# A change to a kernel

A Trainium2 kernel in raw Bass. Each change is traced through the code before it is run; then its result is given, and at the end why.

## The inputs

From the reference program:

~~~python
kernel_name = 'mk_vit_tower_postln_d1_tok_img256_r4_67c5bc'
~~~

The reference program's inputs, by name, type and shape:

~~~text
x: float32 [64, 64, 64, 64]
L0_tok_ln_q_w: float32 [64]
L0_tok_ln_q_b: float32 [64]
L0_tok_Wq: float32 [64, 64]
L0_tok_ln_kv_w: float32 [64]
L0_tok_ln_kv_b: float32 [64]
L0_tok_Wkv: float32 [128, 64]
L0_tok_proj_w: float32 [64, 64]
L0_tok_proj_b: float32 [64]
L0_attn_a: float32 [64]
L0_attn_W_B: float32 [64, 64]
L0_attn_b_B: float32 [64]
L0_attn_W_C: float32 [64, 64]
L0_attn_b_C: float32 [64]
L0_attn_W_D: float32 [64, 64]
L0_attn_b_D: float32 [64]
L0_ffn_sW1: float32 [64, 64]
L0_ffn_sb1: float32 [64]
L0_ffn_sW2: float32 [64, 128]
L0_ffn_sb2: float32 [128]
L0_ffn_sW3: float32 [128, 64]
L0_ffn_sb3: float32 [64]
L0_ffn_eW1: float32 [4, 64, 128]
L0_ffn_eb1: float32 [4, 128]
L0_ffn_eW2: float32 [4, 128, 64]
L0_ffn_eb2: float32 [4, 64]
L0_ffn_eW3: float32 [4, 64, 64]
L0_ffn_eb3: float32 [4, 64]
L0_ffn_gW: float32 [64, 4]
L0_ffn_gb: float32 [4]
~~~

## The kernel

This version passes the check below. Parts that the changes do not touch are left out, as marked.

~~~python
from contextlib import ExitStack
import numpy as np
import concourse.bass as bass
from concourse import mybir
ALU = mybir.AluOpType
ACT = mybir.ActivationFunctionType
AX = mybir.AxisListType
F32 = mybir.dt.float32
F32R = mybir.dt.float32r
P = 128
B, C, H, W = 64, 64, 64, 64
S = 4
N_PIX = S * S
HEADS = 8
D = C // HEADS
HW = (H // S) * (W // S)
PAIRS = B // 2
UNITS = PAIRS
PX = H * W
PT = HW // 2
CH = 512
NC = PX // 2 // CH
G32 = HW // 8
E = 4
NF = 4
DT = 1.0 / HW
L = 16
NCK = HW // L
EPS = 1e-5
ITERS = PAIRS // 2
G = 2 * HW // P
K_ONES, K_CEN, K_EYE, K_IND, K_AVG, K_UP, K_EPS, K_SEL, K_END = 0, 128, 256, 384, 448, 512, 528, 529, 1041
V_LNQW, V_LNQB, V_LNKW, V_LNKB, V_PROJB, V_A, V_BB, V_BC, V_BD, N_VEC = range(10)
T_RAW, T_PROJ, T_VEC, T_END = 0, 384, 512, 512 + N_VEC
R_SSM, R_EW1, R_SW1, R_B3, R_SW2, R_GW, R_SW3, R_EW2, R_EW3, R_GB, R_EB, R_CC, R_END = (
    0, 384, 896, 1088, 1216, 1344, 1376, 1440, 1696, 1824, 1828, 1837, 1901)
# ... lines 37 to 42 stand in the diff
HS = HP // L
N_PIECE = HP // CH
Q = HS // 2
N_BLOCK, STEPS = 4, L // 4
STORE = 16
VALUE_ORDER = (0, 2, 1, 3)
N_PRE = 4
N_SUM = N_PIX - N_PRE
N_RES = 4
def shape_constants():
    k = np.zeros((P, K_END), np.float32)
    blocks = np.kron(np.eye(2), np.ones((C, C))) / C
    k[:, K_ONES:K_CEN] = blocks
    k[:, K_CEN:K_EYE] = np.eye(P) - blocks
    k[:, K_EYE:K_IND] = np.eye(P)
    for b in range(2):
        for p in range(P):
            k[p, K_IND + 32 * b + b + 2 * (p // D)] = 1.0
            at = K_AVG + 32 * b + 2 * HEADS * b + p // C
            k[p, at:at + 2 * HEADS:2] = 1.0 / C
    for e in range(E):
        for f in range(E):
            k[:, K_UP + E * e + f] = float(f >= e)
    k[:, K_EPS] = EPS
    for m in range(2):
        for q in range(2):
            for h in range(2):
                for at in (0, LOW):
                    cols = K_SEL + (2 * q + m) * P + C * h
                    k[at + E * m + 2 * q + h, cols:cols + C] = 1.0
    return k
def build(nc, t):
    ctx = ExitStack()
    with ctx:
        def sb(name, *shape):
            return ctx.enter_context(nc.sbuf_tensor("sb_" + name, list(shape), F32))
        def sem(name):
            return ctx.enter_context(nc.semaphore(name))
        ring = [ctx.enter_context(nc.psum_tensor(f"ring{i}", [P, 2, CH], F32)) for i in range(2)]
        qp = ctx.enter_context(nc.psum_tensor("qp", [P, 2, CH], F32))
        bank_sq = ctx.enter_context(nc.psum_tensor("bank_sq", [P, CH], F32))
        bank_ms = ctx.enter_context(nc.psum_tensor("bank_ms", [P, CH], F32))
        banks = [ring[0][:, 0], ring[0][:, 1], ring[1][:, 0], ring[1][:, 1], qp[:, 0], qp[:, 1], bank_sq[:, :], bank_ms[:, :]]
        arena = sb("arena", P, NF * PX)
        hT = sb("hT", P, PAIRS * HW)
        const = sb("const", P, K_END)
        xsq = sb("xsq", P, PX)
        prodk = sb("prodk", P, NC, 2, CH)
        wbc = sb("wbc", P, NC, 2, CH)
        sum16 = sb("sum16", P, 2 * PT)
        means = sb("means", P, NF, 2, 2 * PT)
        qbuf = sb("qbuf", P, 2, 2, PT)
        qstat = sb("qstat", P, 2, PT)
        qrstd = sb("qrstd", P, 2, PT)
        qraw = sb("qraw", P, 2, PT)
        vstat = sb("vstat", P, CH)
        rstd = sb("rstd", P, CH)
        score = sb("score", P, CH)
        wgt = sb("wgt", P, CH)
        smx = sb("smx", P, G32)
        ssm = sb("ssm", P, G32)
        srz = sb("srz", P, G32)
        tok_w = sb("tok_w", P, T_END)
        scaled = prodk[:, 0, 0, 0:3 * P]
        wqkv = sb("wqkv", P, 3, P)
        bqkv = sb("bqkv", P, 4)
        rest_w = sb("rest_w", P, R_END)
        sv = sb("sv", P, N_SV)
        cz = sb("cz", P, L + 1, 2)
        cv = sb("cv", P, L + 1, 2)
        cacc = sb("cacc", P, 2, L // 2, 2)
        far = sb("far", P, 2, 3, 2)
        with (nc.sbuf_tensor("sb_prodv", [P, 2, N_PIX, PT], F32) as prodv,
# ... lines 116 to 122 stand in the diff
        projw = tok_w[:, T_PROJ:T_VEC]
        vecs = tok_w[:, T_VEC:T_END]
        wssm = rest_w[:, R_SSM:R_EW1].rearrange("p (a n) -> p a n", a=3)
        ew1 = rest_w[:, R_EW1:R_SW1].rearrange("p (e n) -> p e n", e=E)
        sw1 = rest_w[:, R_SW1:R_SW1 + P]
        b3 = rest_w[:, R_B3:R_SW2]
        sw2 = rest_w[:, R_SW2:R_GW]
        gw = rest_w[:, R_GW:R_SW3]
        sw3 = rest_w[:, R_SW3:R_EW2]
        ew2 = rest_w[:, R_EW2:R_EW3].rearrange("p (e n) -> p e n", e=E)
        ew3 = rest_w[:, R_EW3:R_GB].rearrange("p (q n) -> p q n", q=2)
        gbias = rest_w[:, R_GB:R_EB]
        ebias = rest_w[:, R_EB:R_CC]
        out_mat = rest_w[:, R_CC:R_END]
        def vec(n):
            return vecs[:, n:n + 1]
        ones64 = const[:, K_ONES:K_CEN]
        centre = const[:, K_CEN:K_EYE]
        eye = const[:, K_EYE:K_IND]
        eps = const[:, K_EPS:K_EPS + 1]
        one = const[:, K_UP + E - 1:K_UP + E]
        def ind(b):
            return const[:, K_IND + 32 * b:K_IND + 32 * b + 32]
        def avg(b):
            return const[:, K_AVG + 32 * b:K_AVG + 32 * b + 32]
        def image_block(w, i):
            return w[C * i:C * i + C, C * i:C * i + C]
        x = arena[:, :].rearrange("p (m b c n) -> p m b c n", m=NF, b=2, c=NC)
        const_in = sem("const_in")
        tok_in = sem("tok_in")
        select_in = sem("select_in")
        rest_in = sem("rest_in")
        coefs = sem("coefs")
        x_in = [sem(f"x_in{m}") for m in range(NF)]
        x_first_half = sem("x_first_half")
        first_sums = sem("first_sums")
# ... lines 159 to 208 left out
        centred_mm = sem("centred_mm")
        centred_squared = sem("centred_squared")
        norm_variance_mm = sem("norm_variance_mm")
        norm_log_ready = sem("norm_log_ready")
        norm_rstd_ready = sem("norm_rstd_ready")
        normed_ready = sem("normed_ready")
        logits_mm = sem("logits_mm")
        logits_copied = sem("logits_copied")
        logits_turned = sem("logits_turned")
        logits_biased = sem("logits_biased")
        logits_max = sem("logits_max")
        logits_shifted = sem("logits_shifted")
        logits_exp = sem("logits_exp")
        logits_sum = sem("logits_sum")
        logits_inverse = sem("logits_inverse")
        gates_ready = sem("gates_ready")
        gates_compared = sem("gates_compared")
        ties_found = sem("ties_found")
        ties_counted = sem("ties_counted")
        wins_ready = sem("wins_ready")
        rank_ready = sem("rank_ready")
        gate_max = sem("gate_max")
        gates_shifted = sem("gates_shifted")
        gates_exp = sem("gates_exp")
        picked = sem("picked")
        picked_sum = sem("picked_sum")
        picked_inverse = sem("picked_inverse")
        routing_ready = sem("routing_ready")
        routing_turned = sem("routing_turned")
        ring_mm = sem("ring_mm")
        taken = [sem(f"taken{r}") for r in range(6)]
        sum_mm = sem("sum_mm")
        sum_taken = sem("sum_taken")
        weights_rounded = sem("weights_rounded")
        weights_split = sem("weights_split")
        squares_high = sem("squares_high")
# ... lines 245 to 250 stand in the diff
        out_square_sum = sem("out_square_sum")
        out_log_ready = sem("out_log_ready")
        out_rstd_ready = sem("out_rstd_ready")
        out_ready = sem("out_ready")
        stored = [sem(f"stored{i}") for i in range(2)]
        def count(value):
            return max(value, 0) if isinstance(value, int) else value
        def pipeline(eng, step, total):
            lead, tail = NF, NF
            for n in range(lead):
                step(n, n % NF)
            with eng.Fori(1, (total - tail) // NF) as k:
                for m in range(NF):
                    step(k * NF + m, m)
            for n in range(total - tail, total):
                step(n, n % NF)
        def drive_bank(h, b, i):
            return banks[6 - 2 * h * b + i]
        carried = 2 + 6 * 4
        mix = arena[:, HP:]
        pos = [0]
        def cut(n):
            a = mix[:, pos[0]:pos[0] + n]
            pos[0] += n
            return a
        h2 = cut(3 * CH).rearrange("p (i n) -> p i n", i=3)
        sq3 = cut(CH)
        ln3 = cut(CH)
        h1s = cut(CH)
        h1e = prodk[:, :, :, :].rearrange("p e m n -> p m e n")
        h2s = cut(4 * CH).rearrange("p (i m n) -> p i m n", i=2, m=2)
        h2e = cut(4 * CH).rearrange("p (m q n) -> p m q n", m=2, q=2)
        h2w = cut(4 * CH).rearrange("p (m q n) -> p m q n", m=2, q=2)
        ysum = cut(CH)
        ysq = cut(CH)
        out_t = cut(2 * CH).rearrange("p (i a n) -> p i a n", i=2, a=2)
# ... lines 287 to 306 left out
        def at(j):
            return slice(j * HS, (j + 1) * HS)
        def piece(n, size=CH):
            return slice(n * size, (n + 1) * size)
# ... lines 311 to 318 left out
        def tokens_of(g):
            return slice((g % 2) * HS + (g // 2) * P, (g % 2) * HS + (g // 2 + 1) * P)
        bank_cen, bank_var, bank_base = banks[3], banks[4], banks[5]
        bank_sum = banks[7]
        mix_banks = banks[0:3] + banks[6:7] + [bank_sum, bank_var]
        RING, SIDE = 4, 2
# ... lines 325 to 334 left out
        for i in range(ITERS + 1):
            if i < ITERS:
                book("shared1", i)
                for e in range(E):
                    for m in range(2):
                        book("expert1", i, e, m, side=m if e == SIDE else None)
# ... lines 341 to 345 left out
            if i < ITERS:
# ... lines 347 to 352 left out
        def wait_taken(eng, *use):
            bank, earlier = place[use]
            eng.wait_ge(taken[bank], earlier + 1)
# ... lines 356 to 366 left out
        def relu_expert1(eng, i, e, m):
            if i >= 1:
                wait_made(eng, "expert2", i - 1, 2 * (e // 2) + m)
            relu(eng, h1e[:, m, e], ebias[:, e:e + 1], "expert1", i, e, m)
# ... lines 371 to 380 left out
        def first_patch_sums(eng, b):
            half = slice(b * NC, (b + 1) * NC)
# ... lines 383 to 408 left out
        def by_group(a):
            return a.rearrange("p (a f k) -> p a f k", a=2, f=2)
        def in_order(a):
            return a.rearrange("p (f a k) -> p a f k", a=2, f=2)
        block = ctx.enter_context(nc.Block())
        @block.sync
        def _(sp):
# ... lines 416 to 453 left out
            with sp.Fori(0, ITERS // 2) as k:
                for p in range(2):
                    store(2 * k + p, p)
            for p in range(2):
                sp.wait_ge(stored[p], STORE * (ITERS // 2))
        @block.gpsimd
        def _(pool):
# ... lines 461 to 464 left out
            def shift_scores(u):
                pool.wait_ge(score_max_ready, u + 1)
                pool.tensor_tensor(scores_of(score), scores_of(score), by_patch(smx), ALU.subtract).then_inc(scores_shifted, 1)
# ... lines 468 to 474 left out
                pool.wait_ge(inverse_sum_ready, u + 1)
                pool.tensor_tensor(scores_of(wgt), scores_of(wgt), by_patch(srz), ALU.mult).then_inc(weights_ready, 1)
            def add_pixels(u, k):
                c = VALUE_ORDER[k]
                pool.wait_ge(values_weighted, NC * u + k + 1)
                part = prodv[:, :, :, G32 * c:G32 * (c + 1)]
                pool.tensor_tensor(part[:, :, N_SUM - N_PRE:N_SUM], part[:, :, N_SUM - N_PRE:N_SUM], part[:, :, N_SUM:N_PIX],
                                   ALU.add).then_inc(pixels_added, 1)
            patch_sums_first(pool, 1, 1)
            patch_sums_rest(pool, 1)
            shift_scores(0)
            weigh_scores(0)
            norm_scores(0)
            def step(n, m):
                nxt = not isinstance(n, int) or n + 1 < UNITS
                nxt2 = not isinstance(n, int) or n + 2 < UNITS
                if nxt2:
                    patch_sums_first(pool, n + 2, (m + 2) % NF)
                    patch_sums_rest(pool, n + 2)
                if nxt:
                    shift_scores(n + 1)
                add_pixels(n, 0)
                if nxt:
                    weigh_scores(n + 1)
                add_pixels(n, 1)
                if nxt:
                    norm_scores(n + 1)
                add_pixels(n, 2)
                add_pixels(n, 3)
            pipeline(pool, step, UNITS)
            pool.wait_ge(rest_in, 16)
            pool.wait_ge(projected_mm, UNITS)
            pool.tensor_copy(exact[:, H_B3:H_SEL], b3).then_inc(weights_rounded, 1)
            pool.wait_ge(select_in, 16)
            pool.tensor_copy(exact[:, H_SEL:H_ONES], const[:, K_SEL:K_END]).then_inc(weights_rounded, 1)
# ... lines 510 to 516 stand in the diff
                pool.wait_ge(centred_squared, i + 1)
                pool.wait_ge(norm_variance_mm, i)
                pool.tensor_tensor(parts_q[:, 0, :], sq3, one.to_broadcast([P, CH]), ALU.mult).then_inc(squares_high, 1)
                pool.wait_ge(squares_high, i)
                pool.tensor_tensor(parts_q[:, 1, :], sq3, parts_q[:, 0, :].bitcast(F32), ALU.subtract).then_inc(squares_split, 1)
            for i in range(1, ITERS):
                split_squares(i)
        @block.scalar
        def _(act):
            act.preload_act_table_set("natural_log_exp_and_others")
            def take_means(u, m):
                act.wait_ge(patch_summed, u + 1)
                if isinstance(u, int) and u == 0:
                    act.wait_ge(first_sums, 4)
                act.activation(means[:, m, 0, :], sum16[:, :], ACT.Copy, scale=1.0 / N_PIX).then_inc(mean_taken, 1)
                act.activation(means[:, m, 1, :], sum16[:, :], ACT.Square, scale=1.0 / N_PIX).then_inc(mean_taken, 1)
            def q_square(u):
                act.wait_ge(query_mm, u + 1)
                act.wait_ge(q_log_ready, u)
                act.activation(qstat[:, :, :], qp[:, :, 0:PT], ACT.Square).then_inc(q_mean_squared, 1)
            def q_rstd(u):
                act.wait_ge(q_variance_ready, u + 1)
                act.activation(qstat[:, :, :], qstat[:, :, :], ACT.Ln, bias=eps).then_inc(q_log_ready, 1)
                act.wait_ge(q_log_ready, u + 1)
                act.wait_ge(q_scaled, u)
                act.activation(qrstd[:, :, :], qstat[:, :, :], ACT.Exp, scale=-0.5).then_inc(q_rstd_ready, 1)
            def query(u, m):
                act.wait_ge(q_scaled, u + 1)
                act.wait_ge(keys_times_q, count(NC * u - NC))
                act.activation(qbuf[:, m % 2], qraw[:, :, :], ACT.Identity,
                               scale=float(C) ** -0.5, bias=bqkv[:, 0:1]).then_inc(q_ready, 1)
            def squares(u, m, b):
                if isinstance(u, int) and u == 0:
                    act.wait_ge(*((x_first_half, 16) if b == 0 else (x_in[0], 16)))
                elif b == 0:
                    act.wait_ge(x_in[m], x_count(u, m))
                    act.wait_ge(pixel_square_mm, u)
                half = slice(b * (PX // 2), (b + 1) * (PX // 2))
# ... lines 555 to 569 left out
            act.activation(wqkv[:, :, :].rearrange("p a n -> p (a n)"), banks[0][:, 0:3 * P], ACT.Copy).then_inc(weights_centred, 1)
# ... lines 571 to 588 left out
            def scale_out():
# ... lines 590 to 592 left out
                for o, dst in enumerate((out_z, out_v)):
                    for j in range(L):
                        act.activation(dst[:, j], out_mat, ACT.Copy, scale=cz[:, j + 1, o:o + 1]).then_inc(scaled_out, 1)
# ... lines 596 to 653 left out
            def out_sq(i):
                act.wait_ge(out_rows_mm, i + 1)
                act.wait_ge(out_square_sum, i)
                act.activation(ysq, bank_base[:, :], ACT.Square).then_inc(out_squared, 1)
# ... lines 658 to 663 left out
            def copy_logits(i):
                act.wait_ge(logits_mm, i + 1)
                act.wait_ge(logits_turned, i)
                act.activation(lg_rows, bank_var[:, 0:P], ACT.Copy).then_inc(logits_copied, 1)
# ... lines 668 to 682 left out
            silu(1, 2)
            relu_expert1(act, 0, 1, 0)
            silu(1, 3)
            relu_expert1(act, 0, 2, 0)
            act.preload_act_table_set("natural_log_exp_and_others")
            exp_logits(0)
            norm_rstd(1)
            exp_gates(0)
            for i in range(ITERS + 2):
                live, ahead, behind = i < ITERS, i + 1 < ITERS, i >= 2
                if i > 0:
                    if live:
                        copy_logits(i)
                        relu_shared1(act, i)
                    if ahead:
                        norm_sq(i + 1)
                    if live:
                        exp_logits(i)
                    if behind:
                        out_sq(i - 2)
                    if live:
                        relu_expert1(act, i, 0, 0)
                        relu_expert1(act, i, 1, 0)
                        exp_gates(i)
                        relu_expert1(act, i, 2, 0)
                        relu_expert1(act, i, 3, 0)
                        relu_shared2(act, i, 0)
                    if ahead:
                        norm_rstd(i + 1)
                if live:
                    for n in range(2):
                        relu_expert2(act, i, n)
                if behind:
                    out_rstd(i - 2)
                if live:
                    for n in range(2, 4):
# ... lines 719 to 724 stand in the diff
            pe.wait_ge(weights_scaled, 3)
            pe.matmul(banks[0][:, 0:3 * P], centre, scaled[:, :],
                      start=True, stop=True).then_inc(setup_mm, 1)
            pe.matmul(banks[1][:, 0:1], raw[:, 0 * P:1 * P], vec(V_LNQB), start=True, stop=True)
            pe.matmul(banks[1][:, 1:2], raw[:, 2 * P:3 * P], vec(V_LNKB), start=True, stop=True).then_inc(setup_mm, 1)
            pe.wait_ge(biases_ready, 2)
            pe.matmul(banks[2][:, 0:1], projw[:, :], bqkv[:, 1:2], start=True, stop=True).then_inc(setup_mm, 1)
            pe.wait_ge(weights_centred, 1)
            def query(u, m):
                pe.wait_ge(mean_taken, 2 * u + 2)
                pe.wait_ge(q_scaled, u)
                pe.wait_ge(tokens_ready, count(u - 2))
                pe.wait_ge(weights_centred, 1)
                for half in range(2):
                    at = slice(half * PT, (half + 1) * PT)
                    out = slice(C * half, C * half + C)
                    for i in range(2):
                        pix = means[C * i:C * i + C, m, :, at]
                        mm = pe.matmul(qp[out, i, 0:2 * PT], image_block(ones64, i), pix, start=True, stop=True)
                for half in range(2):
                    at = slice(half * PT, (half + 1) * PT)
                    out = slice(C * half, C * half + C)
                    for i in range(2):
                        mm = pe.matmul(qp[out, i, 2 * PT:3 * PT], image_block(wqkv[:, 0, :], i),
                                       means[C * i:C * i + C, m, 0, at], start=True, stop=True)
                mm.then_inc(query_mm, 1)
            def head_sums(bank, what, b, src):
                for c in range(NC):
                    mm = pe.matmul(bank[32 * c:32 * c + 32, :], what, src[c], start=(b == 0), stop=(b == 1))
                return mm
            def pixel_means(u, m):
                pe.wait_ge(x_in[m], x_count(u, m))
                pe.wait_ge(scores_scaled, u)
                for b in range(2):
                    mm = head_sums(bank_ms, avg(b), b, [x[:, m, b, c] for c in range(NC)])
                mm.then_inc(pixel_mean_mm, 1)
# ... lines 761 to 796 left out
            def project(u, lo, hi):
# ... lines 798 to 804 left out
                for n in range(lo, hi):
                    for i in range(2):
                        for half in range(2):
                            rows_of = slice(C * half, C * half + C)
# ... lines 809 to 882 left out
            def direct(h, b, s):
# ... lines 884 to 887 left out
                pe.matmul(banks[2 * b + s][:, :], wssm[:, 2, :], tokens_at(h, b, STEPS)[:, :, s * Q:(s + 1) * Q],
                          start=True, stop=False, skip_group_check=True)
            def local(h, b):
                pe.wait_ge(scan_step[h], min(2 * (STEPS * b + STEPS - 1), 2 * L - 3))
                for i in range(2):
                    for s in range(2):
                        pe.matmul(banks[2 * b + s][C * i:C * i + C, :], image_block(wssm[:, 1, :], s),
                                  block_of(z[h], b, i)[C * s:C * s + C], start=False, stop=False, skip_group_check=True)
            def from_before(h, b):
                pe.wait_ge(scaled_out, 2 * L)
                pe.wait_ge(carry_step[h], carried)
                for j in range(STEPS):
                    for o, (mat, state) in enumerate(((out_z, zin), (out_v, vin))):
                        for i in range(2):
                            for s in range(2):
                                rows_of = slice(C * s, C * s + C)
                                mm = pe.matmul(banks[2 * b + s][C * i:C * i + C, j * Q:(j + 1) * Q], mat[rows_of, STEPS * b + j, :],
                                               state[rows_of, h * HS + i * Q:h * HS + (i + 1) * Q],
                                               start=False, stop=(o == 1), skip_group_check=True)
# ... lines 907 to 913 left out
                        for s in range(2):
                            direct(1, b, s)
                for b in range(N_BLOCK):
                    local(h, b)
                for b in range(N_BLOCK):
                    from_before(h, b)
            def centre_rows(i):
                pe.wait_ge(normed_ready, i)
                pe.wait_ge(residual_ready, i * 2 * N_RES // ITERS + 1)
                pe.matmul(bank_cen[:, :], centre, tokens_in(i), start=True, stop=True).then_inc(centred_mm, 1)
            def variance_first():
                pe.wait_ge(centred_squared, 1)
                pe.matmul(bank_var[:, :], ones64, sq3, start=True, stop=True).then_inc(norm_variance_mm, 1)
            def variance_part(i, part):
                if part == 0:
                    pe.wait_ge(logits_biased, i)
                    pe.wait_ge(squares_split, i)
                    wait_taken(pe, "expert1", i - 1, SIDE, 1)
                mm = pe.matmul(bank_var[:, :], exact[:, H_ONES:H_END], parts_q[:, part, :], start=(part == 0), stop=(part == 1))
                if part == 1:
                    mm.then_inc(norm_variance_mm, 1)
            def logits(i):
                pe.wait_ge(normed_ready, i + 1)
                pe.wait_ge(norm_log_ready, i + 1)
                for g in range(G):
                    mm = pe.matmul(bank_var[32 * g:32 * g + 32, 0:P], gw[:, :], h2[:, i % 3, tokens_of(g)],
                                   start=True, stop=True)
                mm.then_inc(logits_mm, 1)
            def turn_logits(i):
                pe.wait_ge(logits_copied, i + 1)
                pe.transpose(bank_var[:, P:2 * P], lg_rows, eye).then_inc(logits_turned, 1)
            def claim(*use):
                bank, earlier = place[use]
                pe.wait_ge(taken[bank], earlier)
                return bank_of(*use)
            def out_rows(i):
# ... lines 950 to 955 stand in the diff
            def shared_first(i):
                pe.wait_ge(normed_ready, i + 1)
                pe.matmul(claim("shared1", i)[:, :], sw1, h2[:, i % 3, :], start=True, stop=True).then_inc(ring_mm, 1)
            def experts_first(i):
                for e in range(E):
                    if e == SIDE:
                        pe.wait_ge(sum_taken, count(i - 1))
                        pe.wait_ge(logits_biased, i + 1)
                    pair = [claim("expert1", i, e, m) for m in range(2)]
                    for m in range(2):
                        rows = slice(C * m, C * m + C)
                        pe.matmul(pair[m][:, :], ew1[rows, e, :], h2[rows, i % 3, :], start=True, stop=True).then_inc(ring_mm, 1)
            def shared_second(i):
                wait_taken(pe, "shared1", i)
                pair = [claim("shared2", i, m) for m in range(2)]
# ... lines 971 to 984 stand in the diff
                    pe.matmul(claim("spread", i, n)[:, :], exact[0:N_ROUTE, H_SEL + n * P:H_SEL + (n + 1) * P],
                              route[0:N_ROUTE, :], start=True, stop=True).then_inc(ring_mm, 1)
            def experts_second(i):
                for n in range(4):
                    im, q = n % 2, n // 2
                    bank = claim("expert2", i, n)
                    for h in range(2):
                        wait_taken(pe, "expert1", i, 2 * q + h, im)
                        mm = pe.matmul(bank[C * h:C * h + C, :], ew2[:, 2 * q + h, :], h1e[:, im, 2 * q + h],
                                       start=True, stop=True)
                    mm.then_inc(ring_mm, 1)
            def third_layers(i):
                for im in range(2):
                    wait_taken(pe, "shared2", i, im)
                    pe.matmul(bank_sum[C * im:C * im + C, :], sw3[:, :], h2s[:, i % 2, im], start=False, stop=False,
                              skip_group_check=True)
                for q in range(2):
                    for im in range(2):
                        wait_taken(pe, "spread", i, 2 * q + im)
                        mm = pe.matmul(bank_sum[C * im:C * im + C, :], ew3[:, q, :], h2w[:, im, q], start=False, stop=(q == 1),
                                       skip_group_check=True)
                mm.then_inc(sum_mm, 1)
            def turn_routing(i):
                pe.wait_ge(routing_ready, i + 1)
                pe.wait_ge(out_ready, count(i - 1))
                for g in range(G):
                    mm = pe.transpose(bank_base[0:2 * E, g * P:(g + 1) * P], wmoe[:, 2 * E * g:2 * E * (g + 1)], eye)
                mm.then_inc(routing_turned, 1)
            pe.wait_ge(gelu_ready, N_PIECE + 4)
            centre_rows(0)
            pe.wait_ge(gelu_ready, 2 * N_PIECE)
            pe.wait_ge(route_cleared, 1)
            pe.wait_ge(weights_split, 1)
            variance_first()
            logits(0)
            for i in range(ITERS + 2):
                live, ahead, late = i < ITERS, i + 1 < ITERS, 1 <= i <= ITERS
                if live:
                    shared_first(i)
                if ahead:
                    centre_rows(i + 1)
                if live:
                    turn_logits(i)
                if i >= 2:
                    out_rows(i - 2)
                if live:
# ... lines 1031 to 1038 stand in the diff
                    variance_part(i + 1, 1)
                if live:
                    experts_second(i)
                if late:
                    third_layers(i - 1)
                if ahead:
                    logits(i + 1)
                if live:
                    turn_routing(i)
        @block.vector
        def _(dve):
            n_coefs = [0]
            def link(ins):
                n_coefs[0] += 1
                ins.then_inc(coefs, 1)
                dve.wait_ge(coefs, n_coefs[0])
            dve.wait_ge(tok_in, 16)
            for n, v in ((0, V_LNQW), (1, V_LNKW), (2, V_LNKW)):
                dve.tensor_scalar(scaled[:, n * P:(n + 1) * P], raw[:, n * P:(n + 1) * P], vec(v), None,
                                  ALU.mult).then_inc(weights_scaled, 1)
            def svc(n):
                return sv[:, n:n + 1]
            link(dve.tensor_scalar(svc(SV_A), vec(V_A), DT * DT, None, ALU.mult))
            link(dve.tensor_scalar(svc(SV_S), svc(SV_A), 1.0, None, ALU.add))
            link(dve.reciprocal(svc(SV_S), svc(SV_S)))
            link(dve.scalar_tensor_tensor(svc(SV_NM), svc(SV_A), -1.0, svc(SV_S), ALU.mult, ALU.mult))
            for a, n in ((cz, 0), (cz, 1), (cv, 0), (cv, 1)):
                link(dve.memset(a[:, 0, n:n + 1], float((a is cz) == (n == 0))))
            link(dve.tensor_scalar(cacc[:, 0, 0, :], cz[:, 0, :], svc(SV_NM), None, ALU.mult))
            link(dve.scalar_tensor_tensor(cv[:, 1, :], cv[:, 0, :], svc(SV_S), cacc[:, 0, 0, :], ALU.mult, ALU.add))
            link(dve.tensor_tensor(cz[:, 1, :], cz[:, 0, :], cv[:, 1, :], ALU.add))
            def double_steps(k):
                n_coefs[0] += 2
                for a, acc in ((cz, 0), (cv, 1)):
                    dve.tensor_scalar(cacc[:, acc, 0:k, :], cv[:, 1:k + 1, :], a[:, k, 1:2], None, ALU.mult).then_inc(coefs, 1)
                dve.wait_ge(coefs, n_coefs[0])
# ... lines 1075 to 1095 left out
            def query_var(u):
                dve.wait_ge(q_mean_squared, u + 1)
                dve.tensor_tensor(qstat[:, :, :], qp[:, :, PT:2 * PT], qstat[:, :, :], ALU.subtract).then_inc(q_variance_ready, 1)
# ... lines 1099 to 1102 left out
            def pixel_var(u):
                dve.wait_ge(mean_squared, u + 1)
                dve.wait_ge(pixel_square_mm, u + 1)
                dve.tensor_tensor(vstat[:, :], bank_sq[:, :], vstat[:, :], ALU.subtract).then_inc(variance_ready, 1)
# ... lines 1107 to 1147 left out
            def scan_ahead(h, j):
                if j > 1:
                    dve.wait_ge(scan_step[h], 2 * j - 2)
                if j + 1 < L:
                    dve.wait_ge(force_ready, 2 * N_BLOCK * h + 2 * ((j + 1) // STEPS) + 2)
                    dve.scalar_tensor_tensor(z[h][:, at(j + 1)], z[h][:, at(j - 1)], sv[:, SV_NS:SV_NS + 1],
                                             z[h][:, at(j + 1)], ALU.mult, ALU.add).then_inc(scan_step[h], 1)
            def scan_on(h, j):
                if j > 1:
                    dve.wait_ge(scan_step[h], 2 * j - 2)
                dve.scalar_tensor_tensor(z[h][:, at(j)], z[h][:, at(j - 1)], sv[:, SV_G:SV_G + 1], z[h][:, at(j)],
# ... lines 1159 to 1163 left out
            def scan_last(h):
                dve.wait_ge(scan_step[h], 2 * L - 3)
                dve.tensor_tensor(seqs(vel, h), z[h][:, at(L - 1)], z[h][:, at(L - 2)],
                                  ALU.subtract).then_inc(scan_step[h], 1)
# ... lines 1168 to 1253 left out
            def carry(h):
                ends = z[h][:, at(L - 1)], seqs(vel, h)
# ... lines 1256 to 1281 left out
            def by_row(a):
                return a.rearrange("p (n e) -> p n e", e=E)
            def spread(a):
                return a[:, :, None].to_broadcast([P, 8, E])
            def routing(i):
# ... lines 1287 to 1289 left out
                dve.tensor_tensor(lg.rearrange("p (g m e) -> p g m e", g=G, m=2), turned,
                                  gbias[:, None, None, :].to_broadcast([P, G, 2, E]), ALU.add).then_inc(logits_biased, 1)
# ... lines 1292 to 1294 left out
                dve.tensor_tensor(by_row(lgx), by_row(lg), spread(mx), ALU.subtract).then_inc(logits_shifted, 1)
# ... lines 1296 to 1301 left out
                dve.wait_ge(logits_inverse, i + 1)
                dve.tensor_tensor(by_row(gat), by_row(lgx), spread(rc), ALU.mult).then_inc(gates_ready, 1)
                dve.wait_ge(gates_ready, i + 1)
                dve.tensor_reduce(m1, by_row(gat), AX.X, ALU.max).then_inc(gate_max, 1)
            def gates_from_max(i):
                m1 = l8[:, 3, :]
                dve.wait_ge(gate_max, i + 1)
                dve.tensor_tensor(by_row(pick), by_row(gat), spread(m1), ALU.subtract).then_inc(gates_shifted, 1)
            def ranks(i):
                own = by_row(gat)[:, :, :, None].to_broadcast([P, 8, E, E])
                other = by_row(gat)[:, :, None, :].to_broadcast([P, 8, E, E])
                square = "p (n e f) -> p n e f"
                up = const[:, K_UP:K_EPS].rearrange("p (e f) -> p e f", f=E)[:, None, :, :].to_broadcast([P, 8, E, E])
                bt, ti = beat.rearrange(square, e=E, f=E), tie.rearrange(square, e=E, f=E)
                dve.tensor_tensor(bt, other, own, ALU.is_ge).then_inc(gates_compared, 1)
                dve.tensor_tensor(ti, other, own, ALU.is_equal).then_inc(ties_found, 1)
                dve.wait_ge(ties_found, i + 1)
                dve.tensor_tensor(ti, ti, up, ALU.mult).then_inc(ties_counted, 1)
                dve.wait_ge(ties_counted, i + 1)
                dve.tensor_tensor(beat, beat, tie, ALU.subtract).then_inc(wins_ready, 1)
                dve.wait_ge(wins_ready, i + 1)
                dve.tensor_reduce(by_row(lg), bt, AX.X, ALU.add).then_inc(rank_ready, 1)
            def chosen(i):
                tot, inv = l8[:, 4, :], l8[:, 5, :]
                dve.wait_ge(rank_ready, i + 1)
                dve.wait_ge(gates_exp, i + 1)
                dve.scalar_tensor_tensor(pick, lg, 1.5, pick, ALU.is_lt, ALU.mult).then_inc(picked, 1)
                dve.wait_ge(picked, i + 1)
                dve.tensor_reduce(tot, by_row(pick), AX.X, ALU.add).then_inc(picked_sum, 1)
                dve.wait_ge(picked_sum, i + 1)
                dve.reciprocal(inv, tot).then_inc(picked_inverse, 1)
                dve.wait_ge(picked_inverse, i + 1)
                dve.wait_ge(routing_turned, i)
                dve.tensor_tensor(by_row(wmoe), by_row(pick), spread(inv), ALU.mult).then_inc(routing_ready, 1)
            def route_low(i):
                dve.wait_ge(routing_high, i + 1)
# ... lines 1338 to 1343 stand in the diff
                q, m = n // 2, n % 2
                dve.tensor_tensor(h2w[:, m, q], bank_of("spread", i, n)[:, :], h2e[:, m, q],
                                  ALU.mult).then_inc(taken[place["spread", i, n][0]], 1)
            def total(i):
                dve.wait_ge(sum_mm, i + 1)
                dve.wait_ge(out_rows_mm, i)
                dve.scalar_tensor_tensor(ysum, bank_sum[:, :], ebias[:, 8:9], h2[:, i % 3, :],
                                         ALU.add, ALU.add).then_inc(sum_taken, 1)
            def rows(a):
                return a.rearrange("p (n c) -> p n c", c=C)
            def square_sum(i):
                dve.wait_ge(out_squared, i + 1)
                dve.wait_ge(out_rstd_ready, i)
                dve.tensor_reduce(y8[:, 0, :], rows(ysq), AX.X, ALU.add).then_inc(out_square_sum, 1)
            def finish(i, p):
                dve.wait_ge(out_rstd_ready, i + 1)
                dve.wait_ge(stored[p], count((i - p) * (STORE // 2)))
                dve.tensor_tensor(out_t[:, p].rearrange("p a (n c) -> p (a n) c", c=C), rows(bank_base[:, :]),
                                  y8[:, 1, :][:, :, None].to_broadcast([P, 8, C]),
                                  ALU.mult).then_inc(out_ready, 1)
            normed(0)
            for i in range(ITERS + 2):
                live, ahead, late, behind = i < ITERS, i + 1 < ITERS, 1 <= i <= ITERS, i >= 2
                if i == 0:
                    routing(0)
                    for e in range(E - 1):
                        relu_expert1(dve, 0, e, 1)
                    for m in range(2):
                        relu_expert1(dve, 0, E - 1, m)
                    for m in range(2):
                        relu_shared2(dve, 0, m)
                    gates(0)
                    gates_from_max(0)
                elif live:
                    routing(i)
                    gates(i)
                    relu_expert1(dve, i, 0, 1)
                    gates_from_max(i)
                    for e in range(1, E):
# ... lines 1383 to 1402 left out
                    route_low(i)
_OUT = (B, HW, C)
def _in_order(out):
    out = np.asarray(out).reshape(2, L // 2, HS // 2 // NCK, NCK, 2, 2, 2, C)
    return np.ascontiguousarray(out.transpose(0, 4, 2, 6, 3, 1, 5, 7)).reshape(_OUT)
def _blocks(out, cols, w):
    out[0:C, cols:cols + C] = w
    out[C:P, cols + C:cols + 2 * C] = w
def _by_pixel(x):
    x = np.asarray(x).reshape(PAIRS, P, 2 * NC, G32 * S // W, S, W // S, S)
    return np.ascontiguousarray(x.transpose(0, 1, 2, 4, 6, 3, 5)).reshape(PAIRS, P, PX)
def _tokenizer_pack(a):
    out = np.zeros((P, T_END), np.float32)
    wkv = a["L0_tok_Wkv"]
    for n, w in enumerate((a["L0_tok_Wq"], wkv[0:C], wkv[C:2 * C], a["L0_tok_proj_w"])):
        _blocks(out, T_RAW + n * P, w.T)
    for n, name in enumerate(("tok_ln_q_w", "tok_ln_q_b", "tok_ln_kv_w", "tok_ln_kv_b", "tok_proj_b",
                              "attn_a", "attn_b_B", "attn_b_C", "attn_b_D")):
        for i in range(2):
            out[C * i:C * i + C, T_VEC + n] = a["L0_" + name]
    return out
def _rest_pack(a):
    out = np.zeros((P, R_END), np.float32)
    for n, name in enumerate("BCD"):
        _blocks(out, R_SSM + n * P, a["L0_attn_W_" + name].T)
    out[:, R_SW3:R_EW2] = a["L0_ffn_sW3"]
    for i in range(2):
        r = slice(C * i, C * i + C)
        out[r, R_SW2:R_SW2 + P] = a["L0_ffn_sW2"]
        out[r, R_CC:R_END] = a["L0_attn_W_C"].T
        out[r, R_GW + E * i:R_GW + E * i + E] = a["L0_ffn_gW"]
        out[r, R_SW1 + C * i:R_SW1 + C * i + C] = a["L0_ffn_sW1"]
        out[r, R_EB + 6] = a["L0_ffn_sb1"]
        for e in range(E):
            at = R_EW1 + e * P
            out[r, at:at + P] = a["L0_ffn_eW1"][e]
# ... lines 1439 to 1445 stand in the diff
        out[:, R_EW2 + e * C:R_EW2 + (e + 1) * C] = a["L0_ffn_eW2"][e]
        out[:, R_EB + e] = a["L0_ffn_eb1"][e]
    out[:, R_GB:R_EB] = a["L0_ffn_gb"]
    out[:, R_EB + 7] = a["L0_ffn_sb2"]
    return out
def kernel(**inputs):
    import concourse.bacc as _bacc
    from concourse.bass_utils import run_bass_kernel_spmd as _run
    a = {n: np.asarray(v) for n, v in inputs.items()}
    arrays = {
        "x": _by_pixel(a["x"]),
        "tok_w": _tokenizer_pack(a),
        "rest_w": _rest_pack(a),
        "const": shape_constants(),
    }
    nc = _bacc.Bacc("TRN2", target_bir_lowering=False, num_devices=1)
    t = {n: nc.dram_tensor(n, v.shape, F32, kind="ExternalInput").ap() for n, v in arrays.items()}
    t["out"] = nc.dram_tensor("out", (ITERS, P, 4 * P), F32, kind="ExternalOutput").ap()
    build(nc, t)
    r = _run(nc, [arrays], core_ids=[0])
    return _in_order(r.results[0]["out"])
~~~

## The check

Each version is built for the chip and then run in the instruction-level simulator with its race detector on. The run must end, and the outputs must be finite and agree with the reference within bounds. A version can fail by a data race, a semaphore race, a deadlock, NaN or inf, wrong values, a read of memory that it has not written, or a refusal by the build. The simulator fills memory that was never written with NaN and refuses most reads of bytes that still belong to an earlier tile.

## Change 1, to the kernel above

~~~diff
--- before.py
+++ after.py
@@ -37,6 +37,7 @@
 H_B3, H_SEL, H_ONES, H_END = 0, P, 5 * P, 6 * P
 LOW = 32
 N_ROUTE = LOW + 2 * E
+TWICE = 64
 SV_A, SV_S, SV_NM, SV_F, SV_FB, SV_CD, SV_NS, SV_G, N_SV = range(9)
 N_COEFS = 17 + 4 * 4
 HP = PAIRS * HW // 2
@@ -116,7 +117,6 @@
               nc.sbuf_tensor("sb_rows", [P, 2 * NC, N_PIX // 2, G32], F32) as rows):
             pass
         exact = ctx.enter_context(nc.sbuf_tensor("sb_exact", [P, H_END], F32R))
-        b3_low = ctx.enter_context(nc.sbuf_tensor("sb_b3_low", [P, P], F32R))
         route = ctx.enter_context(nc.sbuf_tensor("sb_route", [P, CH], F32R))
         parts_q = ctx.enter_context(nc.sbuf_tensor("sb_parts_q", [P, 2, CH], F32R))
         raw = tok_w[:, T_RAW:T_PROJ]
@@ -245,6 +245,7 @@
         squares_split = sem("squares_split")
         routing_high = sem("routing_high")
         routing_low = sem("routing_low")
+        routing_doubled = sem("routing_doubled")
         route_cleared = sem("route_cleared")
         out_rows_mm = sem("out_rows_mm")
         out_squared = sem("out_squared")
@@ -510,7 +511,9 @@
             pool.tensor_copy(exact[:, H_ONES:H_END], const[:, K_ONES:K_CEN]).then_inc(weights_rounded, 1)
             pool.memset(route[:, :].bitcast(F32), 0.0).then_inc(route_cleared, 1)
             pool.wait_ge(weights_rounded, 3)
-            pool.tensor_tensor(b3_low[:, :], b3, exact[:, H_B3:H_SEL].bitcast(F32), ALU.subtract).then_inc(weights_split, 1)
+            pool.wait_ge(route_cleared, 1)
+            low = slice(TWICE, TWICE + N_ROUTE)
+            pool.tensor_tensor(exact[low, H_B3:H_SEL], b3[low, :], exact[low, H_B3:H_SEL].bitcast(F32), ALU.subtract).then_inc(weights_split, 1)
             def split_squares(i):
                 if i > 1:
                     pool.wait_ge(gates_shifted, i)
@@ -719,6 +722,8 @@
                         relu_expert2(act, i, n)
                     act.wait_ge(routing_turned, i + 1)
                     act.activation(in_order(route[0:2 * E, :]), by_group(bank_base[0:2 * E, :]), ACT.Copy).then_inc(routing_high, 1)
+                    act.activation(in_order(route[TWICE:TWICE + 2 * E, :]), by_group(bank_base[0:2 * E, :]),
+                                   ACT.Copy).then_inc(routing_doubled, 1)
         @block.tensor
         def _(pe):
             pe.wait_ge(const_in, 16)
@@ -950,6 +955,7 @@
                 pe.wait_ge(sum_taken, i + 1)
                 pe.wait_ge(out_ready, i)
                 pe.wait_ge(routing_low, min(i + 2, ITERS))
+                pe.wait_ge(routing_doubled, 2 * min(i + 2, ITERS))
                 for g in range(G):
                     mm = pe.matmul(bank_base[:, g * P:(g + 1) * P], ysum[:, tokens_of(g)], centre, start=True, stop=True)
                 mm.then_inc(out_rows_mm, 1)
@@ -971,14 +977,13 @@
                 for m in range(2):
                     rows = slice(C * m, C * m + C)
                     pe.matmul(pair[m][:, :], sw2[rows, :], h1s[rows, :], start=True, stop=True).then_inc(ring_mm, 1)
-            def bias_part(i, part):
-                if part == 0:
-                    pe.wait_ge(routing_low, i + 1)
-                    pe.wait_ge(sum_taken, i)
-                    if i + 1 < ITERS:
-                        wait_taken(pe, "expert1", i + 1, SIDE, 0)
-                by = exact[0:N_ROUTE, H_B3:H_SEL] if part == 0 else b3_low[0:N_ROUTE, :]
-                pe.matmul(bank_sum[:, :], by, route[0:N_ROUTE, :], start=(part == 0), stop=False, skip_group_check=True)
+            def routed_bias(i):
+                pe.wait_ge(routing_doubled, 2 * i + 2)
+                pe.wait_ge(sum_taken, i)
+                if i + 1 < ITERS:
+                    wait_taken(pe, "expert1", i + 1, SIDE, 0)
+                pe.matmul(bank_sum[:, :], exact[0:TWICE + N_ROUTE, H_B3:H_SEL], route[0:TWICE + N_ROUTE, :],
+                          start=True, stop=False, skip_group_check=True)
             def spread_routes(i):
                 pe.wait_ge(routing_low, i + 1)
                 for n in range(4):
@@ -1031,8 +1036,7 @@
                     experts_first(i)
                     shared_second(i)
                 if late:
-                    bias_part(i - 1, 0)
-                    bias_part(i - 1, 1)
+                    routed_bias(i - 1)
                     spread_routes(i - 1)
                 if ahead:
                     variance_part(i + 1, 0)
@@ -1338,6 +1342,8 @@
                 high = route[0:2 * E, :].bitcast(F32)
                 dve.tensor_tensor(in_order(route[LOW:LOW + 2 * E, :]), by_group(bank_base[0:2 * E, :]), in_order(high),
                                   ALU.subtract).then_inc(routing_low, 1)
+                dve.tensor_tensor(in_order(route[TWICE + LOW:TWICE + LOW + 2 * E, :]), by_group(bank_base[0:2 * E, :]), in_order(high),
+                                  ALU.subtract).then_inc(routing_doubled, 1)
             def weigh(i, n):
                 wait_made(dve, "spread", i, n)
                 wait_taken(dve, "expert2", i, n)
@@ -1439,7 +1445,7 @@
         for q in range(2):
             out[r, R_EW3 + q * C:R_EW3 + (q + 1) * C] = a["L0_ffn_eW3"][2 * q + i]
             out[r, R_EB + 4 + q] = a["L0_ffn_eb2"][2 * q + i]
-        for at in (0, LOW):
+        for at in (0, LOW, TWICE, TWICE + LOW):
             out[at + E * i:at + E * i + E, R_B3 + C * i:R_B3 + C * i + C] = a["L0_ffn_eb3"]
         out[r, R_EB + 8] = a["L0_ffn_sb3"]
     for e in range(E):
~~~

### Trace

1. The hunks, in order.
- `TWICE = 64` is added, and SBUF tensor `b3_low` is removed.
- Semaphore `routing_doubled` is added.
- Pool now writes `exact[64:104, H_B3:H_SEL]` in place, after an added wait on `route_cleared`.
- ACT gains a second copy from `bank_base[0:8]` to `route[64:72]`.
- `out_rows` gains a wait on `routing_doubled`.
- `bias_part` (two matmuls, K = 40) becomes `routed_bias` (one matmul, K = 104). The call site follows.
- DVE `route_low` gains a second subtraction from `bank_base[0:8]` into `route[96:104]`.
- `_rest_pack` places `L0_ffn_eb3` at rows 0, 32, 64 and 96.

2. Is the algebra kept? Rows 0..7 of `route` hold the high part and rows 32..39 the low part. Rows 64..71 repeat the high part and rows 96..103 repeat the low part. In `exact`, rows 0..7 and 32..39 hold rounded b3, while rows 64..71 and 96..103 hold b3 minus rounded b3. The K = 104 product is (high + low) × (rounded + remainder), which is what the two old matmuls summed. The packed rows are `at + E*i` with E = 4, so i = 0 and 1 fill eight rows per group, none overlapping. The algebra holds.

3. Are all 104 rows written? Pool executes `pool.memset(route[:, :].bitcast(F32), 0.0)` over all 128 partitions, so rows 8..31, 40..63 and 72..95 are zero. `exact[:, H_B3:H_SEL]` is copied from `b3` on all partitions, and the pack starts from zeros. The gap rows 72..95 of `exact` become 0 - 0. No unwritten byte enters the contraction.

4. Could the in-place pool operation race? `exact[low, ...]` is both second input and output with the same pattern. `pool.wait_ge(weights_rounded, 3)` orders it after the three copies. PE waits `weights_split` at 1 before `variance_first()`, well before iteration 1's `routed_bias(0)`. Nothing reads `b3_low` any more. `spread_routes` reads other columns, H_SEL onward, at rows 0..39. Closed.

5. Are the operands legal? ACT reads partitions from 0 and writes from 64, and DVE writes from 96. Both starts are quadrant starts with 8 partitions. Pool covers 64..103 for both inputs and the output. The DVE instruction has one PSUM input and one SBUF input, so the rule on two SBUF inputs in different quadrants does not apply. The matmul operands both start at partition 0 with K = 104, M = 128 and N = 512, one bank. Both are F32R tensors, written as such by engines. Legal as far as the lines show.

6. Can `routing_doubled` be met by the wrong increments? ACT adds 1 and DVE adds 1 per i. `routed_bias(0)` in PE iteration 1 waits for 2. ACT's copy for i = 1 needs `routing_turned` at 2, from `turn_routing(1)`, issued at the end of PE iteration 1 after that wait. So at the wait the total cannot exceed 2. In iteration 8, `routed_bias(7)` waits for 16 and `out_rows(6)` also waits for 2 × 8 = 16. ACT's ninth increment follows `turn_routing(8)`, later on the PE queue. At the end, `out_rows(ITERS - 1)` waits for 2 × ITERS = 32, since ITERS is 16. The value needs every increment each time, so no ambiguity.

7. Could the added waits lock? ACT's copy i needs only `routing_turned`, already awaited for its neighbour. DVE's second subtraction follows its first and needs `routing_high`. In `out_rows(i)`, the added wait for 2 * min(i + 2, ITERS) sits beside the one on `routing_low` for min(i + 2, ITERS), the same trip, whose producers are the same stages. No new cycle.

8. Is `route` overwritten while read? The write for i = 1 follows `routing_turned` = 2. PE issues `turn_routing(1)` after `routed_bias(0)` and `spread_routes(0)`. The Trainium skill's TensorE page says MATMULs start and complete in program order, so those reads are finished. DVE's write at 96 follows through `routing_high`. Closed.

9. Who touches `bank_base` after each transpose? ACT issues two reads:
`act.activation(in_order(route[0:2 * E, :]), by_group(bank_base[0:2 * E, :]), ACT.Copy).then_inc(routing_high, 1)`
and then the copy to `route[TWICE:...]`, which increments `routing_doubled`. DVE issues `dve.wait_ge(routing_high, i + 1)` and reads `bank_base[0:2 * E, :]` twice. For i = 0, completion of ACT's first copy raises `routing_high` to 1. That releases DVE, while the same moment lets ACT run its second copy.

10. Does anything separate ACT's second read from DVE's reads? DVE waits on `routing_high`, incremented by the first copy only. `routing_doubled` is awaited only by PE, in `routed_bias` and `out_rows`. ACT waits on nothing from DVE between its copies. Before the change the single ACT read ended before DVE's read began. Now ACT copy 2 and DVE subtractions 1 and 2 all address bank 5, partitions 0..7, quadrant 0, unordered. The same holds in a middle trip, i = 7, and at i = 15.

11. Does it matter that both only read? The Trainium skill's PSUM page says that two engines on one bank × quadrant collide, ScalarE read with VectorE read included, and that the hardware does not arbitrate. Columns are all 512 for both, but even disjoint columns would collide. The destinations in SBUF are distinct, so the only conflict is at the bank.

12. Is the next writer of the bank safe? `out_rows(0)` in PE iteration 2 waits for `routing_doubled` 4, covering both readers of i = 0 and 1. `turn_routing(1)` follows `routed_bias(0)`'s wait for 2. Write against read is closed; only the read pair remains.

13. The forecast: values, coverage, counts and progress come out intact. The one opening is the unordered ACT and DVE access to `bank_base`, from trip 0 on. Left-out DVE lines before `route_low` may delay it in time, but the printed waits give no order. A PSUM bank conflict is expected first; the doubt is whether the check counts a pair of reads.

Verdict before the run: it fails with a data race (chance of passing: 36 in 100).

### Result

The version failed with a data race.

~~~text
PsumBankConflict: PSUM bank conflict (core 0): DVE READ(qp) and the earlier Activation READ(qp) both use PSUM bank 5, partitions 0-31, and nothing orders them: the earlier instruction is Activation instruction #476 and engine DVE is only synchronized with Activation instructions through #475.
Prior Instruction I-1616 : ACT Activation out=[dt.float32r@sb_route_set+32768:[[512, 8], [128, 2], [256, 2], [1, 128]]] in=[dt.float32@qp_set+512:[[1024, 8], [1, 512]], 0, 1, 0] func=ActivationFunctionType.Copy  update:S[routing_doubled]++1
Current Instruction I-10097 : DVE TensorTensor wait:S[routing_high]>=1 out=[dt.float32r@sb_route_set+16384:[[512, 8], [128, 2], [256, 2], [1, 128]]] in=[dt.float32@qp_set+512:[[1024, 8], [1, 512]], dt.float32@sb_route_set:[[512, 8], [128, 2], [256, 2], [1, 128]]] op=AluOpType.subtract  update:S[routing_low]++1
~~~

## Trying a fix

Step 10 found this. Activation instruction #476 is I-1616, the second copy, signalling `routing_doubled`; DVE's I-10097 is the first subtraction, waiting only for `routing_high` >= 1, which covers #475. `route_low` must also await the second copy before both its bank 5 reads.

~~~diff
--- before.py
+++ after.py
@@ -1340,4 +1340,5 @@
             def route_low(i):
                 dve.wait_ge(routing_high, i + 1)
+                dve.wait_ge(routing_doubled, 2 * i + 1)
                 high = route[0:2 * E, :].bitcast(F32)
                 dve.tensor_tensor(in_order(route[LOW:LOW + 2 * E, :]), by_group(bank_base[0:2 * E, :]), in_order(high),
~~~

Before `route_low(i)`, ACT has added i + 1 and DVE i, so 2 * i + 1 requires the second ACT copy. ACT's next increment needs `turn_routing(i + 1)`, behind PE's wait for 2 * i + 2, so it cannot stand in for a missing one. The copy awaits nothing from this DVE stage, so no cycle appears. The remaining risk is a hidden fault in the K = 104 matmul or the partition ranges. Chance of passing: 88 in 100.

The patched version passed the check.

The patched version passed, which confirms that the added wait orders ACT's second read before both DVE reads of bank 5; it was not run on a chip. The patch cures the fault and keeps the single K = 104 matmul. It gives up only the overlap of that copy with the subtractions, which was itself the fault. The wait in `route_low` is one way to order the reads, not the only one: ACT's second copy could instead wait for both DVE reads. The passing run also clears the doubt that the try left about the matmul and the partition ranges, as far as the check reaches.

## Why change 1 failed

The deciding rule is on the Trainium skill's PSUM page: two engines may not access one bank × quadrant at once, reads included. Before the change, DVE's wait for `routing_high` covered ACT's only read in this exchange. By that page a real overlap on a chip raises `PSUM_COLLISION` and mostly gives the readers wrong data, so a chip could be harmed too. This kernel on a chip: not run.

The trace in hindsight. Steps 9 and 10 decided it, and both hold. Recounted, the PE waits hold as well: 2 for `routed_bias(0)`, 4 for `out_rows(0)`, 16 for `routed_bias(7)` and `out_rows(6)`, 32 for `out_rows(15)`. The result settles step 13's doubt "whether the check counts a pair of reads": it does. It also shows that the left-out DVE lines before `route_low` did not order the pair. The patched version passed with the rest of the change in place, in line with step 13's "values, coverage, counts and progress come out intact".

To carry over. When an access to a PSUM bank is added after an instruction whose semaphore releases another engine onto that bank and quadrant, check that something orders the new access against the other engine's accesses, in either direction; on trn2 read against read also collides.
